# A change to a kernel

A Trainium2 kernel in Tile. Each change is traced through the code before it is run; then its result is given, and at the end why.

## The inputs

From the reference program:

~~~python
kernel_name = 'mk_seq_preln_d1_jaxref_r8_f7b0b5'
_drawn_inputs = setup_inputs
def setup_inputs(seed: int=0):
    np.random.seed(seed)
    _w = jnp.asarray
    def _L0_attn_setup():
        import jax, jax.numpy as jnp
        import numpy as np
        import math
        DIM, NHEAD, WINDOW = (128, 16, 128)
        DK = DIM // NHEAD
        key = jax.random.key(seed)
        k1, k2, k3 = jax.random.split(key, 3)
        x = jax.random.normal(k1, (4, 256, DIM), dtype=jnp.float32)
        w_qkv = jax.random.normal(k2, (3 * DIM, DIM), dtype=jnp.float32) * (1.0 / math.sqrt(DIM))
        w_proj = jax.random.normal(k3, (DIM, DIM), dtype=jnp.float32) * (1.0 / math.sqrt(DIM))
        return {'x': x, 'w_qkv': w_qkv, 'w_proj': w_proj}
    _L0_attn_in = _L0_attn_setup()
    def _L0_ffn_setup():
        import jax, jax.numpy as jnp
        import numpy as np
        TOPK = 8
        BN_EPS = 1e-05
        key = jax.random.key(seed)
        ks = jax.random.split(key, 5)
        b, n, d = (2, 128, 128)
        h, nk, kd = (8, 32, 128)
        ne = nk * nk
        scale = 0.02
        return {'inputs': jax.random.normal(ks[0], (b, n, d), jnp.float32), 'gamma': jnp.ones((d,), jnp.float32), 'beta': jnp.zeros((d,), jnp.float32), 'w_q': jax.random.normal(ks[1], (2 * h * kd, d), jnp.float32) * scale, 'keys': jax.random.normal(ks[2], (h, nk, 2, kd), jnp.float32) * scale, 'key_in': jax.random.normal(ks[3], (ne, d), jnp.float32) * scale, 'key_out': jax.random.normal(ks[4], (ne, d), jnp.float32) * scale}
    _L0_ffn_in = _L0_ffn_setup()
    _d = {'L0_attn_x': _L0_attn_in['x'], 'L0_attn_w_qkv': _L0_attn_in['w_qkv'], 'L0_attn_w_proj': _L0_attn_in['w_proj'], 'L0_ffn_gamma': _L0_ffn_in['gamma'], 'L0_ffn_beta': _L0_ffn_in['beta'], 'L0_ffn_w_q': _L0_ffn_in['w_q'], 'L0_ffn_keys': _L0_ffn_in['keys'], 'L0_ffn_key_in': _L0_ffn_in['key_in'], 'L0_ffn_key_out': _L0_ffn_in['key_out']}
    _x0 = _d['L0_attn_x']
    _d['L0_attn_x'] = jax.random.normal(jax.random.fold_in(jax.random.key(seed), 1), (16, 512, 128), dtype=_x0.dtype)
    del _x0
    return _d
def setup_inputs(seed=0):
    import zlib
    import numpy as np
    out = dict(_drawn_inputs(seed))
    spreads = {'L0_ffn_gamma': (1.0, 0.6), 'L0_ffn_beta': (0.0, 0.8)}
    factors = {'L0_ffn_w_q': 8.0, 'L0_ffn_keys': 8.0, 'L0_ffn_key_in': 8.0, 'L0_ffn_key_out': 8.0}
    for name, (base, spread) in spreads.items():
        noise = np.random.default_rng([zlib.crc32(name.encode()), seed]).standard_normal(out[name].shape)
        drawn = base * np.exp(spread * noise) if base else spread * noise
        out[name] = jnp.asarray(drawn.astype(out[name].dtype))
    for name, factor in factors.items():
        out[name] = (out[name] * factor).astype(out[name].dtype)
    return out
~~~

## The kernel

This version passes the check below.

~~~python
import math
from contextlib import ExitStack
import concourse.bass as bass
import concourse.tile as tile
from concourse import mybir
from concourse._compat import with_exitstack
from concourse.masks import make_identity
F32 = mybir.dt.float32
BF16 = mybir.dt.bfloat16
I32 = mybir.dt.int32
U32 = mybir.dt.uint32
AF = mybir.ActivationFunctionType
ALU = mybir.AluOpType
AX = mybir.AxisListType
PSUM = bass.MemoryType.PSUM
P = 128
EPS = 1e-5
MASKED = 1e9
HIGHEST = 3.4028234663852886e38
LOWEST = -HIGHEST
def bc(ap, axis, n):
    ap = ap.unsqueeze(axis)
    shape = list(ap.shape)
    shape[axis] = n
    return ap.to_broadcast(shape)
def together(*steps):
    steps = list(steps)
    while steps:
        steps = [s for s in steps if next(s, steps) is not steps]
@with_exitstack
def kernel_body(
    ctx: ExitStack,
    tc: tile.TileContext,
    x: bass.AP,
    w_qkv: bass.AP,
    w_proj: bass.AP,
    gamma: bass.AP,
    beta: bass.AP,
    w_q: bass.AP,
    keys: bass.AP,
    key_in: bass.AP,
    key_out: bass.AP,
    out: bass.AP,
):
    nc = tc.nc
    B, T, D = x.shape
    NH = 16
    DK = D // NH
    NQ = T // P
    NG = NH // 4
    H, NK = keys.shape[0], keys.shape[1]
    NE = NK * NK
    NBLK = NE // P
    TOPK = 8
    CH = 4
    NCH = B // CH
    const = ctx.enter_context(tc.tile_pool(name="const", bufs=1))
    keep = ctx.enter_context(tc.tile_pool(name="keep", bufs=1))
    w_qkv_sb = const.tile([P, 3, D], F32, name="w_qkv_sb")
    nc.scalar.dma_start(w_qkv_sb, w_qkv.rearrange("(c o) d -> o c d", o=P))
    w_proj_sb = const.tile([P, D], F32, name="w_proj_sb")
    nc.scalar.dma_start(w_proj_sb, w_proj)
    xs = []
    for b in range(B):
        t = keep.tile([P, NQ, D], F32, name=f"x_{b}")
        nc.sync.dma_start(t, x[b].rearrange("(t p) d -> p t d", p=P))
        xs.append(t)
    gb = const.tile([P, 2], F32, name="gb")
    nc.scalar.dma_start(gb[:, 0:1], gamma.unsqueeze(1))
    nc.scalar.dma_start(gb[:, 1:2], beta.unsqueeze(1))
    key_out_sb = const.tile([P, NBLK, D], F32, name="key_out_sb")
    nc.scalar.dma_start(key_out_sb, key_out.rearrange("(c p) d -> p c d", p=P))
    ident = const.tile([P, P], F32, name="ident")
    make_identity(nc, ident)
    ident_bf = const.tile([P, P], BF16, name="ident_bf")
    nc.vector.tensor_copy(ident_bf, ident)
    eps = const.tile([P, 1], F32, name="eps")
    nc.gpsimd.memset(eps, EPS)
    band_f = const.tile([P, 2, P], F32, name="band_f")
    nc.gpsimd.memset(band_f, 0.0)
    for i, sign in ((0, 1), (1, -1)):
        nc.gpsimd.affine_select(
            out=band_f[:, i], in_=band_f[:, i], compare_op=ALU.is_ge, fill=-MASKED,
            base=0, pattern=[[sign, P]], channel_multiplier=-sign,
        )
    band = const.tile([P, 2, P], BF16, name="band")
    nc.vector.tensor_copy(band, band_f)
    sel = const.tile([P, 2, NK, NK], BF16, name="sel")
    for v in range(2):
        nc.vector.tensor_tensor(
            sel[:, v],
            bc(ident_bf[:, 64 * v : 64 * v + 32], 2, NK),
            bc(ident_bf[:, 64 * v + 32 : 64 * v + 64], 1, NK),
            ALU.add,
        )
    iota_i = const.tile([P, NK, TOPK], I32, name="iota_i")
    nc.gpsimd.iota(iota_i, pattern=[[1, NK], [0, TOPK]], base=0, channel_multiplier=0)
    iota = const.tile([P, NK, TOPK], BF16, name="iota")
    nc.vector.tensor_copy(iota, iota_i)
    rank_i = const.tile([P, H, TOPK], I32, name="rank_i")
    nc.gpsimd.iota(rank_i, pattern=[[0, H], [-1, TOPK]], base=TOPK, channel_multiplier=0)
    rank = const.tile([P, H, TOPK], BF16, name="rank")
    nc.vector.tensor_copy(rank, rank_i)
    wqT = const.tile([P, D], F32, name="wqT")
    wkT = const.tile([P, D], F32, name="wkT")
    wvT = const.tile([P, D], F32, name="wvT")
    wprojT = const.tile([P, D], F32, name="wprojT")
    key_inT = const.tile([P, NE], F32, name="key_inT")
    wsim = const.tile([P, H * 2 * NK], F32, name="wsim")
    with tc.tile_pool(name="prep", bufs=1) as prep, tc.tile_pool(
        name="prep_ps", bufs=2, space=PSUM
    ) as prep_ps:
        wt_ps = prep_ps.tile([P, 4, P], F32, tag="pp", name="wt_ps")
        for c in range(3):
            nc.tensor.transpose(wt_ps[:, c], w_qkv_sb[:, c], ident)
        nc.tensor.transpose(wt_ps[:, 3], w_proj_sb, ident)
        nc.vector.tensor_copy(wqT, wt_ps[:, 0])
        nc.vector.tensor_copy(wkT, wt_ps[:, 1])
        nc.vector.tensor_copy(wvT, wt_ps[:, 2])
        nc.vector.tensor_copy(wprojT, wt_ps[:, 3])
        key_in_sb = prep.tile([P, NBLK, D], F32, name="key_in_sb")
        nc.scalar.dma_start(key_in_sb, key_in.rearrange("(c p) d -> p c d", p=P))
        keys_sb = prep.tile([P, 2, 2, D], F32, name="keys_sb")
        nc.scalar.dma_start(
            keys_sb.rearrange("q c p d -> q c (p d)"),
            keys.rearrange("(c a) k p d -> (a k) c (p d)", c=2),
        )
        w_q_sb = prep.tile([P, 2 * H, D], F32, name="w_q_sb")
        nc.scalar.dma_start(w_q_sb, w_q.rearrange("(c k) d -> k c d", k=P))
        for half in range(2):
            ki_ps = prep_ps.tile([P, 4, P], F32, tag="pp", name=f"ki_ps_{half}")
            for c in range(4):
                nc.tensor.transpose(ki_ps[:, c], key_in_sb[:, 4 * half + c], ident)
            nc.scalar.copy(
                key_inT[:, 512 * half : 512 * half + 512],
                ki_ps.rearrange("p c e -> p (c e)"),
            )
        keysT = prep.tile([P, 2, 2, P], F32, name="keysT")
        kt_ps = prep_ps.tile([P, 4, P], F32, tag="pp", name="kt_ps")
        for c in range(2):
            for s in range(2):
                nc.tensor.transpose(kt_ps[:, 2 * c + s], keys_sb[:, c, s], ident)
        nc.vector.tensor_copy(keysT.rearrange("p c s k -> p (c s) k"), kt_ps)
        ws_ps = prep_ps.tile([P, H * 2 * NK], F32, tag="pp", name="ws_ps")
        for h in range(H):
            for s in range(2):
                col = (2 * h + s) * NK
                nc.tensor.matmul(
                    ws_ps[:, col : col + NK],
                    lhsT=w_q_sb[:, s * H + h],
                    rhs=keysT[:, h // 4, s, (h % 4) * NK : (h % 4 + 1) * NK],
                    start=True,
                    stop=True,
                )
        nc.vector.tensor_copy(wsim, ws_ps)
    far = ctx.enter_context(tc.tile_pool(name="far", bufs=1, space=bass.MemoryType.DRAM))
    xT = [far.tile([P, T], F32, name=f"xT_{b}") for b in range(B)]
    bn_st = keep.tile([P, B, 6], F32, name="bn_st")
    out_v = out.rearrange("b (t p) d -> b p t d", p=P)
    with ExitStack() as at:
        ln = at.enter_context(tc.tile_pool(name="ln", bufs=2))
        fix = at.enter_context(tc.tile_pool(name="fix", bufs=1))
        w2 = at.enter_context(tc.tile_pool(name="w2", bufs=2))
        w3 = at.enter_context(tc.tile_pool(name="w3", bufs=3))
        dr = at.enter_context(tc.tile_pool(name="dr", bufs=2, space=bass.MemoryType.DRAM))
        ps_s = at.enter_context(tc.tile_pool(name="ps_s", bufs=2, space=PSUM))
        ps_e = at.enter_context(tc.tile_pool(name="ps_e", bufs=2, space=PSUM))
        ps_m = at.enter_context(tc.tile_pool(name="ps_m", bufs=2, space=PSUM))
        VW = 32
        vaug = []
        for i in range(3):
            v = fix.tile([P, NQ, NH, VW], F32, name=f"vaug_{i}")
            nc.gpsimd.memset(v, 0.0)
            nc.gpsimd.memset(v[:, :, :, DK : DK + 1], 1.0)
            vaug.append(v)
        NR = 96
        NU, NBUF = B * NG, 6
        qst, kst = [], []
        for i in range(NBUF):
            q = fix.tile([P, 4, T], BF16, name=f"qst_{i}")
            nc.gpsimd.memset(q, 0.0)
            qst.append(q)
            k = fix.tile([P, 4, T], BF16, name=f"kst_{i}")
            nc.vector.memset(k, 1.0)
            kst.append(k)
        pieced = {}
        attns = {}
        def ln_stats(c, name):
            mv = ln.tile([P, CH * NQ, 2], F32, tag=f"mv{name}", name=f"mv{name}_{c}")
            for i in range(CH * NQ):
                st = ln.tile([P, 6], F32, tag="st", name=f"st{name}_{c}_{i}", bufs=4)
                nc.vector.bn_stats(st, xs[c * CH + i // NQ][:, i % NQ])
                nc.vector.bn_aggr(mv[:, i], st)
            rstd = ln.tile([P, CH * NQ], F32, tag=f"rs{name}", name=f"rs{name}_{c}")
            nc.scalar.activation(rstd, mv[:, :, 1], AF.Sqrt, bias=eps)
            nc.vector.reciprocal(rstd, rstd)
            return mv, rstd
        def normalised_T(b, mv, rstd, dst, tag):
            xn = w2.tile([P, NQ, D], F32, tag="xn", name=f"{tag}_{b}")
            for t in range(NQ):
                i = (b % CH) * NQ + t
                nc.vector.tensor_scalar(
                    xn[:, t], xs[b][:, t], mv[:, i, 0:1], rstd[:, i : i + 1],
                    ALU.subtract, ALU.mult,
                )
            ps = ps_m.tile([P, NQ, P], F32, tag="m", name=f"{tag}_ps_{b}")
            for t in range(NQ):
                nc.tensor.transpose(ps[:, t], xn[:, t], ident)
            nc.scalar.copy(dst, ps.rearrange("p t q -> p (t q)"))
        def pieces(full, dst, n):
            rest = w2.tile([P, T], F32, tag="rest", name=f"rest_{n}")
            nc.gpsimd.tensor_copy(dst[:, 0], full)
            nc.gpsimd.tensor_tensor(rest, full, dst[:, 0], ALU.subtract)
            nc.gpsimd.tensor_copy(dst[:, 1], rest)
            nc.gpsimd.tensor_tensor(dst[:, 2], rest, dst[:, 1], ALU.subtract)
        def prepare(b, mv, rstd):
            xnT = w2.tile([P, T], F32, tag="xnT", name=f"xnT_{b}")
            normalised_T(b, mv, rstd, xnT, "xn")
            yield
            yield
            for what, w in (("q", wqT), ("k", wkT)):
                ps = ps_m.tile([P, T], F32, tag="m", name=f"{what}_ps_{b}")
                nc.tensor.matmul(ps, lhsT=w, rhs=xnT, start=True, stop=True)
                full = w2.tile([P, T], F32, tag="full", name=f"{what}f_{b}")
                nc.scalar.mul(full, ps, 1.0 / math.sqrt(DK) if what == "q" else 1.0)
                yield
                yield
                pc = w2.tile([P, 3, T], BF16, tag="pc", name=f"{what}p_{b}")
                pieces(full, pc, f"{what}_{b}")
                via = dr.tile([3, P, T], BF16, tag=f"{what}v", name=f"{what}v_{b}")
                nc.sync.dma_start(via.rearrange("s c t -> c s t"), pc)
                pieced[what, b] = via
                yield
            va = vaug[b % 3]
            v_ps = ps_m.tile([P, NQ, NH, DK], F32, tag="m", name=f"v_ps_{b}")
            for t in range(NQ):
                nc.tensor.matmul(
                    v_ps[:, t].rearrange("p h k -> p (h k)"),
                    lhsT=xnT[:, t * P : (t + 1) * P], rhs=wvT, start=True, stop=True,
                )
            nc.vector.tensor_copy(va[:, :, :, 0:DK], v_ps)
            yield
        def lay(n):
            b, g = divmod(n, NG)
            for what, st in (("q", qst[n % NBUF]), ("k", kst[n % NBUF])):
                src = pieced[what, b].rearrange("s (h d) t -> s d h t", d=DK)
                for i in range(3):
                    for j in range(3):
                        r = (3 * i + j) * DK
                        nc.sync.dma_start(
                            st[r : r + DK], src[i if what == "q" else j, :, 4 * g : 4 * g + 4]
                        )
        def near(t):
            return [u for u in (t - 1, t, t + 1) if 0 <= u < NQ]
        def greatest(n):
            q, k = qst[n % NBUF], kst[n % NBUF]
            top = w2.tile([P, NQ, 4], F32, tag="mx", name=f"mx_{n}")
            for t in range(NQ):
                us = near(t)
                k0, w = us[0] * P, len(us) * P
                for h in range(4):
                    s_ps = ps_s.tile([P, 3, P], F32, tag="s", name=f"s_ps_{n}_{t}_{h}")
                    nc.tensor.matmul(
                        s_ps[:, 0:3:2] if len(us) == 3 else s_ps[:, int(t == 0)],
                        lhsT=ident_bf, rhs=band if len(us) == 3 else band[:, int(t == 0)],
                        start=True, stop=False, skip_group_check=True,
                    )
                    s = s_ps.rearrange("p u k -> p (u k)")[:, 0:w]
                    nc.tensor.matmul(
                        s, lhsT=q[0:NR, h, t * P : (t + 1) * P], rhs=k[0:NR, h, k0 : k0 + w],
                        start=False, stop=True, skip_group_check=True,
                    )
                    nc.vector.tensor_reduce(top[:, t, h : h + 1], s, AX.X, ALU.max)
                yield
            mp = w2.tile([P, NQ, 3, 4], BF16, tag="mp", name=f"mp_{n}")
            rest = w2.tile([P, NQ, 4], F32, tag="mr", name=f"mr_{n}")
            nc.vector.tensor_scalar_mul(mp[:, :, 0], top, -1.0)
            nc.vector.scalar_tensor_tensor(
                rest, top, -1.0, mp[:, :, 0], ALU.mult, ALU.subtract
            )
            nc.vector.tensor_copy(mp[:, :, 1], rest)
            nc.vector.tensor_tensor(mp[:, :, 2], rest, mp[:, :, 1], ALU.subtract)
            mT_ps = ps_m.tile([12, NQ, P], BF16, tag="m", name=f"mT_ps_{n}")
            for t in range(NQ):
                nc.tensor.transpose(
                    mT_ps[:, t], mp[:, t].rearrange("p s h -> p (s h)"), ident_bf
                )
            mT = w2.tile([12, T], BF16, tag="mT", name=f"mT_{n}")
            nc.scalar.copy(mT, mT_ps.rearrange("r t q -> r (t q)"))
            for i in range(3):
                nc.sync.dma_start(q[NR + i : NR + i + 1], mT[4 * i : 4 * i + 4])
        def attend(n):
            b, g = divmod(n, NG)
            q, k, va = qst[n % NBUF], kst[n % NBUF], vaug[b % 3]
            if g == 0:
                attns[b] = w2.tile([P, NQ, NH, DK], F32, tag="attn", name=f"attn_{b}")
            attn = attns[b]
            o_ps = ps_m.tile([P, T], F32, tag="m", name=f"o_ps_{n}")
            for u in range(NQ):
                ts = near(u)
                q0, w = ts[0] * P, len(ts) * P
                pT = w3.tile([P, 4, 3 * P], F32, tag="pT", name=f"pT_{n}_{u}")
                for pair in range(2):
                    e_ps = ps_e.tile([P, 2, T], F32, tag="e", name=f"e_ps_{n}_{u}_{pair}")
                    for j in range(2):
                        nc.tensor.matmul(
                            e_ps[:, j, 0:w],
                            lhsT=k[:, 2 * pair + j, u * P : (u + 1) * P],
                            rhs=q[:, 2 * pair + j, q0 : q0 + w], start=True, stop=True,
                        )
                    nc.scalar.activation(
                        pT[:, 2 * pair : 2 * pair + 2, 0:w], e_ps[:, :, 0:w], AF.Exp
                    )
                for t in ts:
                    if t != u:
                        side = pT[:, :, (t - ts[0]) * P : (t - ts[0] + 1) * P]
                        sign = 1 if t < u else -1
                        nc.gpsimd.affine_select(
                            out=side, in_=side, compare_op=ALU.is_ge, fill=0.0, base=0,
                            pattern=[[0, 4], [sign, P]], channel_multiplier=-sign,
                        )
                for j in range(4):
                    nc.tensor.matmul(
                        o_ps[32 * j : 32 * j + 32, q0 : q0 + w], lhsT=va[:, u, 4 * g + j],
                        rhs=pT[:, j, 0:w], start=u == 0, stop=u == NQ - 1,
                        skip_group_check=True,
                    )
                yield
            oT = w2.tile([P, T], F32, tag="oT", name=f"oT_{n}")
            nc.scalar.copy(oT, o_ps)
            t_ps = ps_m.tile([P, NQ, 4, VW], F32, tag="m", name=f"t_ps_{n}")
            for t in range(NQ):
                nc.tensor.transpose(
                    t_ps[:, t].rearrange("p j k -> p (j k)"), oT[:, t * P : (t + 1) * P], ident
                )
            rec = w2.tile([P, NQ, 4], F32, tag="rec", name=f"rec_{n}")
            nc.vector.reciprocal(rec, t_ps[:, :, :, DK])
            nc.vector.tensor_tensor(
                attn[:, :, 4 * g : 4 * g + 4], t_ps[:, :, :, 0:DK], bc(rec, 3, DK), ALU.mult
            )
            if g < NG - 1:
                return
            a_ps = ps_m.tile([P, NQ, P], F32, tag="m", name=f"a_ps_{b}")
            for t in range(NQ):
                nc.tensor.transpose(a_ps[:, t], attn[:, t].rearrange("p h k -> p (h k)"), ident)
            aT = w2.tile([P, T], F32, tag="aT", name=f"aT_{b}")
            nc.scalar.copy(aT, a_ps.rearrange("p t q -> p (t q)"))
            y_ps = ps_m.tile([P, NQ, D], F32, tag="m", name=f"y_ps_{b}")
            for t in range(NQ):
                nc.tensor.matmul(
                    y_ps[:, t], lhsT=aT[:, t * P : (t + 1) * P], rhs=wprojT, start=True, stop=True
                )
            nc.vector.tensor_add(xs[b], y_ps, xs[b])
        def second_norm(c):
            mv, rstd = ln_stats(c, "b")
            for b in range(c * CH, (c + 1) * CH):
                t = w2.tile([P, T], F32, tag="xnT", name=f"xiT_{b}")
                normalised_T(b, mv, rstd, t, "xi")
                nc.vector.bn_stats(bn_st[:, b], t)
                nc.sync.dma_start(xT[b], t)
        AHEAD, LAID = 2, 4
        norms = {0: ln_stats(0, "a")}
        preparing = iter(())
        for n in range(-2 * NG, NU):
            b, g = n // NG, n % NG
            if g == 0 and b + 2 < B:
                preparing = prepare(b + 2, *norms[(b + 2) // CH])
            if g == 1 and b % CH == CH - 3 and b > 0 and b // CH + 1 < NCH:
                norms[b // CH + 1] = ln_stats(b // CH + 1, "a")
            steps = []
            if n >= 0:
                steps.append(attend(n))
            if 0 <= n + AHEAD < NU:
                steps.append(greatest(n + AHEAD))
            together(*steps, (x for x, _ in zip(preparing, range(2 if g else 4))))
            if g == NG - 1:
                together(preparing)
            if 0 <= n + LAID < NU:
                lay(n + LAID)
            if g == NG - 1 and b % CH == CH - 2 and b > CH:
                second_norm(b // CH - 1)
        second_norm(NCH - 1)
    bn_mv = const.tile([P, 2], F32, name="bn_mv")
    nc.vector.bn_aggr(bn_mv, bn_st.rearrange("p b s -> p (b s)"))
    bn_a = const.tile([P, 1], F32, name="bn_a")
    nc.scalar.activation(bn_a, bn_mv[:, 1:2], AF.Sqrt, bias=eps)
    nc.vector.reciprocal(bn_a, bn_a)
    nc.vector.tensor_mul(bn_a, bn_a, gb[:, 0:1])
    b1 = ctx.enter_context(tc.tile_pool(name="b1", bufs=1))
    b2 = ctx.enter_context(tc.tile_pool(name="b2", bufs=2))
    b3 = ctx.enter_context(tc.tile_pool(name="b3", bufs=3))
    wp = ctx.enter_context(tc.tile_pool(name="wp", bufs=3))
    ps_d = ctx.enter_context(tc.tile_pool(name="ps_d", bufs=2, space=PSUM))
    ps_w = ctx.enter_context(tc.tile_pool(name="ps_w", bufs=2, space=PSUM))
    ps_x = ctx.enter_context(tc.tile_pool(name="ps_x", bufs=2, space=PSUM))
    RUNS = ((0, 1, 8, 0), (1, 1, 4, 8), (2, 2, 2, 12), (4, 4, 1, 16))
    NC = 20
    NPAIR = H // 2
    PROD = 2
    HP = P // 2
    half_8 = const.tile([P, 1], F32, name="half_8")
    nc.gpsimd.memset(half_8, TOPK + 0.5)
    never = const.tile([P, P], BF16, name="never")
    nc.vector.tensor_scalar_mul(never, ident, -(2.0**40))
    def begin(b):
        xt = b2.tile([P, T], F32, tag="xt", name=f"xt_{b}")
        nc.sync.dma_start(xt, xT[b])
        xb = b2.tile([P, T], F32, tag="xb", name=f"xb_{b}")
        nc.vector.tensor_scalar(xb, xt, bn_mv[:, 0:1], bn_a, ALU.subtract, ALU.mult)
        nc.scalar.activation(xb, xb, AF.Identity, bias=gb[:, 1:2])
        pcs = []
        for c in range(PROD, NPAIR):
            s_ps = ps_x.tile([P, T], F32, tag="x", name=f"simT_ps_{b}_{c}")
            nc.tensor.matmul(
                s_ps, lhsT=wsim[:, c * P : (c + 1) * P], rhs=xb, start=True, stop=True
            )
            full = b2.tile([P, T], F32, tag="full", name=f"simT_{b}_{c}")
            nc.scalar.copy(full, s_ps)
            pc = b3.tile([P, 3, T], BF16, tag=f"pc{c}", name=f"pc_{b}_{c}")
            rest = b2.tile([P, T], F32, tag="rest", name=f"rest_{b}_{c}")
            nc.gpsimd.tensor_copy(pc[:, 0], full)
            nc.gpsimd.tensor_tensor(rest, full, pc[:, 0], ALU.subtract)
            nc.gpsimd.tensor_copy(pc[:, 1], rest)
            nc.gpsimd.tensor_tensor(pc[:, 2], rest, pc[:, 1], ALU.subtract)
            pcs.append(pc)
        gel = b2.tile([P, NBLK, T], F32, tag="gel", name=f"gel_{b}")
        for c in range(NBLK):
            d_ps = ps_x.tile([P, T], F32, tag="x", name=f"dn_ps_{b}_{c}")
            nc.tensor.matmul(
                d_ps, lhsT=key_inT[:, c * P : (c + 1) * P], rhs=xt, start=True, stop=True
            )
            nc.scalar.activation(gel[:, c], d_ps, AF.Gelu)
        tc.keep_in_program_order(
            nc.scalar.preload_act_table_set("natural_log_exp_and_others")
        )
        o_sb = b2.tile([P, NQ, D], F32, tag="o_sb", name=f"o_sb_{b}")
        return xb, pcs, gel, o_sb
    def routing(b, t, xb, routed):
        n = f"{b}_{t}"
        sim_ps = ps_x.tile([P, 2 * H, NK], F32, tag="x", name=f"sim_ps_{n}")
        nc.tensor.matmul(
            sim_ps.rearrange("p c k -> p (c k)"), lhsT=xb[:, t * P : (t + 1) * P], rhs=wsim,
            start=True, stop=True,
        )
        sim = b2.tile([P, 2 * H, NK], F32, tag="sim", name=f"sim_{n}")
        nc.scalar.copy(sim, sim_ps)
        top = b2.tile([P, 2 * H, TOPK], F32, tag="top", name=f"top_{n}")
        idx = b2.tile([P, 2 * H, TOPK], U32, tag="idx", name=f"idx_{n}")
        yield
        for c in range(2 * H):
            nc.vector.max(top[:, c], sim[:, c])
        top_v = top.rearrange("p (h s) k -> p h s k", s=2)
        cand = b2.tile([P, H, NC], F32, tag="cand", name=f"cand_{n}")
        for a, na, nb, at in RUNS:
            nc.gpsimd.tensor_tensor(
                cand[:, :, at : at + na * nb].rearrange("p h (a b) -> p h a b", b=nb),
                bc(top_v[:, :, 0, a : a + na], 3, nb), bc(top_v[:, :, 1, 0:nb], 2, na), ALU.add,
            )
        yield
        for c in range(2 * H):
            nc.vector.max_index(idx[:, c], top[:, c], sim[:, c])
            if c % 8 == 7:
                yield
        best = b2.tile([P, H, TOPK], F32, tag="best", name=f"best_{n}")
        left = b2.tile([P, H, NC], F32, tag="left", name=f"left_{n}")
        for h in range(H):
            nc.vector.max(best[:, h], cand[:, h])
        z = b2.tile([P, H, TOPK], F32, tag="z", name=f"z_{n}")
        nc.gpsimd.tensor_tensor(z, best, bc(best[:, :, 0], 2, TOPK), ALU.subtract)
        nc.scalar.activation(z, z, AF.Exp)
        zs = b2.tile([P, H], F32, tag="zs", name=f"zs_{n}")
        for h in range(H):
            nc.vector.match_replace(left[:, h], best[:, h], cand[:, h], LOWEST)
        yield
        chosen = b2.tile([P, H, NC], BF16, tag="chosen", name=f"chosen_{n}")
        nc.vector.tensor_single_scalar(chosen, left, LOWEST, ALU.is_equal)
        code = b2.tile([P, H, 2, TOPK], BF16, tag="code", name=f"code_{n}")
        with nc.allow_low_precision(reason="whole numbers up to 8"):
            for a, na, nb, at in RUNS[:3]:
                nc.vector.tensor_reduce(
                    code[:, :, 0, a : a + na],
                    chosen[:, :, at : at + na * nb].rearrange("p h (a b) -> p h a b", b=nb),
                    AX.X, ALU.add,
                )
        a, na, nb, at = RUNS[3]
        nc.gpsimd.tensor_copy(code[:, :, 0, a : a + na], chosen[:, :, at : at + na])
        nc.gpsimd.tensor_copy(code[:, :, 1], rank)
        idx_f = b2.tile([P, 2 * H, TOPK], BF16, tag="idx_f", name=f"idx_f_{n}")
        nc.vector.tensor_copy(idx_f, idx)
        nc.vector.tensor_reduce(zs, z, AX.X, ALU.add)
        nc.scalar.activation(zs, zs, AF.Ln)
        off = b2.tile([P, H, 2], F32, tag="off", name=f"off_{n}")
        nc.gpsimd.tensor_scalar_mul(off, top_v[:, :, :, 0], -1.0)
        nc.gpsimd.tensor_tensor(off[:, :, 0], off[:, :, 0], zs, ALU.subtract)
        both = b2.tile([P, H], F32, tag="both", name=f"both_{n}", bufs=4)
        nc.gpsimd.tensor_tensor(both, off[:, :, 0], off[:, :, 1], ALU.add)
        yield
        ex = b3.tile([P, 4 * PROD, NK], F32, tag="ex", name=f"ex_{n}")
        for c in range(4 * PROD):
            nc.scalar.activation(ex[:, c], sim[:, c], AF.Exp, bias=off[:, c // 2, c % 2 : c % 2 + 1])
        hot = b2.tile([P, 2 * H, NK, TOPK], BF16, tag="hot", name=f"hot_{n}")
        for part in range(2):
            cs = slice(part * H, part * H + H)
            nc.vector.tensor_tensor(hot[:, cs], bc(iota, 1, H), bc(idx_f[:, cs], 2, NK), ALU.is_equal)
            nc.vector.tensor_tensor(
                hot[:, cs], hot[:, cs],
                bc(code.rearrange("p h s a -> p (h s) a")[:, cs], 2, NK), ALU.mult,
            )
            yield
        hot_v = hot.rearrange("p c k a -> p (c k) a")
        kc_ps = ps_x.tile([P, H // 2, P], F32, tag="x", name=f"kc_ps_{n}")
        for c in range(H // 2):
            for a in range(TOPK):
                nc.tensor.matmul(
                    kc_ps[:, c], lhsT=hot_v[:, c * P : (c + 1) * P, a], rhs=ident_bf,
                    start=c == a == 0, stop=c == H // 2 - 1 and a == TOPK - 1,
                    skip_group_check=True,
                )
            if c % 2:
                yield
        kT = b3.tile([P, H // 2, P], BF16, tag="kcT", name=f"kcT_{n}")
        nc.scalar.copy(kT, kc_ps)
        routed.append((ex, both, kT))
    HB = NBLK // 2
    HI = NK // 2
    def experts(b, t, pcs, gel, routed, o_sb):
        ex, both, kT = routed[0]
        n = f"{b}_{t}"
        ts = slice(t * P, t * P + P)
        ex_v = ex.rearrange("p (h s) k -> p h s k", s=2)
        units = []
        for half in range(2):
            for c in range(PROD):
                units += [(half, c), (half, c + PROD)]
        w_ps = {}
        def keyed(ps, c, half, what, start, stop):
            for v in range(2):
                rows = slice(v * HP, v * HP + HP)
                nc.tensor.matmul(
                    ps[:, v], lhsT=what[rows],
                    rhs=sel[rows, v, half * HI : half * HI + HI].rearrange("p i j -> p (i j)"),
                    start=start, stop=stop,
                )
        def first(u):
            half, c = units[u]
            m = f"{n}_{u}"
            d_ps = ps_d.tile([P, 2, 512], F32, tag="d", name=f"d_ps_{m}")
            keyed(d_ps, c, half, kT[:, c], True, True)
            if c >= PROD:
                out = wp.tile([P, 2, 512], BF16, tag="no", name=f"no_{m}")
                nc.scalar.activation(out, d_ps, AF.Relu, bias=half_8, scale=-1.0)
                return out
            e = wp.tile([P, 2, HI, NK], F32, tag="e", name=f"e_{m}")
            for v in range(2):
                h = 2 * c + v
                nc.gpsimd.tensor_tensor(
                    e[:, v], bc(ex_v[:, h, 0, half * HI : half * HI + HI], 2, NK),
                    bc(ex_v[:, h, 1], 1, HI), ALU.mult,
                )
            w = wp.tile([P, 2, 512], F32, tag="w", name=f"w_{m}", bufs=4)
            nc.vector.scalar_tensor_tensor(
                w, d_ps, TOPK + 0.5, e.rearrange("p v i j -> p v (i j)"), ALU.is_gt, ALU.mult
            )
            return w
        def second(u, out):
            half, c = units[u]
            if c < PROD:
                return out
            m = f"{n}_{u}"
            l_ps = ps_d.tile([P, 2, 512], F32, tag="d", name=f"l_ps_{m}")
            for i in range(3):
                keyed(l_ps, c, half, pcs[c - PROD][:, i, ts], i == 0, False)
            w = wp.tile([P, 2, 512], F32, tag="w", name=f"w_{m}", bufs=4)
            for v in range(2):
                nc.tensor.matmul(l_ps[:, v], lhsT=never, rhs=out[:, v], start=False, stop=True)
            for v in range(2):
                h = 2 * c + v
                nc.scalar.activation(w[:, v], l_ps[:, v], AF.Exp, bias=both[:, h : h + 1])
            return w
        def add(u, w):
            half, c = units[u]
            if half not in w_ps:
                w_ps[half] = ps_w.tile([P, HB, P], F32, tag="w", name=f"w_ps_{n}_{half}")
            last = u + 1 == len(units) or units[u + 1][0] != half
            one = u == 0 or units[u - 1][0] != half
            for v in range(2):
                for k in range(HB):
                    nc.tensor.matmul(
                        w_ps[half][:, k], lhsT=w[:, v, k * P : (k + 1) * P], rhs=ident,
                        start=one and v == k == 0, stop=last and v == 1 and k == HB - 1,
                        is_transpose=True, skip_group_check=True,
                    )
            if last:
                ks = slice(half * HB, half * HB + HB)
                nc.vector.tensor_tensor(g[:, ks], w_ps[half], gel[:, ks, ts], ALU.mult)
        g = b2.tile([P, NBLK, P], F32, tag="g", name=f"g_{n}")
        U = len(units)
        one, two = {}, {}
        for u in range(-2, U):
            if 0 <= u + 2 < U:
                one[u + 2] = first(u + 2)
            if 0 <= u + 1 < U:
                two[u + 1] = second(u + 1, one.pop(u + 1))
            if u >= 0:
                add(u, two.pop(u))
            yield
        yield
        up_ps = ps_x.tile([P, D], F32, tag="x", name=f"up_ps_{n}")
        for k in range(NBLK):
            nc.tensor.matmul(
                up_ps, lhsT=g[:, k], rhs=key_out_sb[:, k], start=k == 0, stop=k == NBLK - 1
            )
        yield
        yield
        nc.vector.tensor_add(o_sb[:, t], up_ps, xs[b][:, t])
        if t == NQ - 1:
            nc.sync.dma_start(out_v[b], o_sb)
    AHEAD = 2
    begun, found = {}, {}
    ending = iter(())
    for i in range(B * NQ + AHEAD):
        steps = [ending]
        j = i - AHEAD
        if j >= 0:
            b, t = divmod(j, NQ)
            xb, pcs, gel, o_sb = begun[b]
            ending = experts(b, t, pcs, gel, found.pop(j), o_sb)
            steps.append(x for x, _ in zip(ending, range(4 * PROD * NPAIR // 4 + 2)))
        if i < B * NQ:
            b, t = divmod(i, NQ)
            if t == 0:
                begun[b] = begin(b)
            found[i] = []
            steps.append(routing(b, t, begun[b][0], found[i]))
        together(*steps)
    together(ending)
_INS = [
    "L0_attn_x", "L0_attn_w_qkv", "L0_attn_w_proj", "L0_ffn_gamma", "L0_ffn_beta",
    "L0_ffn_w_q", "L0_ffn_keys", "L0_ffn_key_in", "L0_ffn_key_out",
]
_OUTS = [((16, 512, 128), "float32")]
def kernel(**inputs):
    import numpy as _np
    import concourse.bacc as _bacc
    import concourse.tile as _tile
    from concourse import mybir as _mybir
    from concourse.bass_utils import run_bass_kernel_spmd as _run
    nc = _bacc.Bacc("TRN2", target_bir_lowering=False, num_devices=1)
    arrays, args = {}, []
    for name in _INS:
        a = _np.ascontiguousarray(inputs[name])
        arrays[f"in_{name}_dram"] = a
        args.append(
            nc.dram_tensor(
                f"in_{name}_dram", a.shape, _mybir.dt.from_np(a.dtype), kind="ExternalInput"
            ).ap()
        )
    for i, (shape, dtype) in enumerate(_OUTS):
        dt = _mybir.dt.from_np(_np.dtype(dtype))
        args.append(nc.dram_tensor(f"out_{i}_dram", shape, dt, kind="ExternalOutput").ap())
    with _tile.TileContext(nc) as tc:
        kernel_body(tc, *args)
    r = _run(nc, [arrays], core_ids=[0])
    got = tuple(r.results[0][f"out_{i}_dram"] for i in range(len(_OUTS)))
    return got[0]
~~~

## The check

Each version is built for the chip and then run in the instruction-level simulator with its race detector on. The run must end, and the outputs must be finite and agree with the reference within bounds. A version can fail by a data race, a semaphore race, a deadlock, NaN or inf, wrong values, a read of memory that it has not written, or a refusal by the build. The simulator fills memory that was never written with NaN and refuses most reads of bytes that still belong to an earlier tile. Tile gives a tile its slot at its first write; tiles of one tag take their slots in the order in which the code first writes them, while other ready work may be reordered; a deadlock over slots is found when the kernel is built.

## Change 1, to the kernel above

~~~diff
--- before.py
+++ after.py
@@ -165,7 +165,12 @@
         dr = at.enter_context(tc.tile_pool(name="dr", bufs=2, space=bass.MemoryType.DRAM))
         ps_s = at.enter_context(tc.tile_pool(name="ps_s", bufs=2, space=PSUM))
         ps_e = at.enter_context(tc.tile_pool(name="ps_e", bufs=2, space=PSUM))
-        ps_m = at.enter_context(tc.tile_pool(name="ps_m", bufs=2, space=PSUM))
+        ps_o = at.enter_context(tc.tile_pool(name="ps_o", bufs=1, space=PSUM))
+        ps_m = at.enter_context(tc.tile_pool(name="ps_m", bufs=1, space=PSUM))
+        def mm(*args, **kw):
+            tc.keep_in_program_order(nc.tensor.matmul(*args, **kw))
+        def tr(out, in_, eye):
+            tc.keep_in_program_order(nc.tensor.transpose(out, in_, eye))
         VW = 32
         vaug = []
         for i in range(3):
@@ -183,18 +188,21 @@
             k = fix.tile([P, 4, T], BF16, name=f"kst_{i}")
             nc.vector.memset(k, 1.0)
             kst.append(k)
-        pieced = {}
-        attns = {}
-        def ln_stats(c, name):
+        pieced, attns, norms = {}, {}, {}
+        tops, probs, outs = {}, {}, {}
+        def ln_stats(c, name, into):
             mv = ln.tile([P, CH * NQ, 2], F32, tag=f"mv{name}", name=f"mv{name}_{c}")
             for i in range(CH * NQ):
                 st = ln.tile([P, 6], F32, tag="st", name=f"st{name}_{c}_{i}", bufs=4)
                 nc.vector.bn_stats(st, xs[c * CH + i // NQ][:, i % NQ])
                 nc.vector.bn_aggr(mv[:, i], st)
+                if i % NQ == NQ - 1:
+                    yield
             rstd = ln.tile([P, CH * NQ], F32, tag=f"rs{name}", name=f"rs{name}_{c}")
             nc.scalar.activation(rstd, mv[:, :, 1], AF.Sqrt, bias=eps)
             nc.vector.reciprocal(rstd, rstd)
-            return mv, rstd
+            into[c] = mv, rstd
+            yield
         def normalised_T(b, mv, rstd, dst, tag):
             xn = w2.tile([P, NQ, D], F32, tag="xn", name=f"{tag}_{b}")
             for t in range(NQ):
@@ -203,42 +211,44 @@
                     xn[:, t], xs[b][:, t], mv[:, i, 0:1], rstd[:, i : i + 1],
                     ALU.subtract, ALU.mult,
                 )
+            yield
             ps = ps_m.tile([P, NQ, P], F32, tag="m", name=f"{tag}_ps_{b}")
             for t in range(NQ):
-                nc.tensor.transpose(ps[:, t], xn[:, t], ident)
+                tr(ps[:, t], xn[:, t], ident)
             nc.scalar.copy(dst, ps.rearrange("p t q -> p (t q)"))
+            yield
         def pieces(full, dst, n):
             rest = w2.tile([P, T], F32, tag="rest", name=f"rest_{n}")
             nc.gpsimd.tensor_copy(dst[:, 0], full)
+            yield
             nc.gpsimd.tensor_tensor(rest, full, dst[:, 0], ALU.subtract)
+            yield
             nc.gpsimd.tensor_copy(dst[:, 1], rest)
+            yield
             nc.gpsimd.tensor_tensor(dst[:, 2], rest, dst[:, 1], ALU.subtract)
-        def prepare(b, mv, rstd):
+            yield
+        def prepare(b):
             xnT = w2.tile([P, T], F32, tag="xnT", name=f"xnT_{b}")
-            normalised_T(b, mv, rstd, xnT, "xn")
-            yield
-            yield
+            yield from normalised_T(b, *norms[b // CH], xnT, "xn")
             for what, w in (("q", wqT), ("k", wkT)):
                 ps = ps_m.tile([P, T], F32, tag="m", name=f"{what}_ps_{b}")
-                nc.tensor.matmul(ps, lhsT=w, rhs=xnT, start=True, stop=True)
+                mm(ps, lhsT=w, rhs=xnT, start=True, stop=True)
                 full = w2.tile([P, T], F32, tag="full", name=f"{what}f_{b}")
                 nc.scalar.mul(full, ps, 1.0 / math.sqrt(DK) if what == "q" else 1.0)
                 yield
-                yield
                 pc = w2.tile([P, 3, T], BF16, tag="pc", name=f"{what}p_{b}")
-                pieces(full, pc, f"{what}_{b}")
+                yield from pieces(full, pc, f"{what}_{b}")
                 via = dr.tile([3, P, T], BF16, tag=f"{what}v", name=f"{what}v_{b}")
                 nc.sync.dma_start(via.rearrange("s c t -> c s t"), pc)
                 pieced[what, b] = via
-                yield
             va = vaug[b % 3]
             v_ps = ps_m.tile([P, NQ, NH, DK], F32, tag="m", name=f"v_ps_{b}")
             for t in range(NQ):
-                nc.tensor.matmul(
+                mm(
                     v_ps[:, t].rearrange("p h k -> p (h k)"),
                     lhsT=xnT[:, t * P : (t + 1) * P], rhs=wvT, start=True, stop=True,
                 )
-            nc.vector.tensor_copy(va[:, :, :, 0:DK], v_ps)
+            nc.scalar.copy(va[:, :, :, 0:DK], v_ps)
             yield
         def lay(n):
             b, g = divmod(n, NG)
@@ -252,134 +262,155 @@
                         )
         def near(t):
             return [u for u in (t - 1, t, t + 1) if 0 <= u < NQ]
-        def greatest(n):
+        def greatest(n, t):
             q, k = qst[n % NBUF], kst[n % NBUF]
-            top = w2.tile([P, NQ, 4], F32, tag="mx", name=f"mx_{n}")
-            for t in range(NQ):
-                us = near(t)
-                k0, w = us[0] * P, len(us) * P
-                for h in range(4):
-                    s_ps = ps_s.tile([P, 3, P], F32, tag="s", name=f"s_ps_{n}_{t}_{h}")
-                    nc.tensor.matmul(
-                        s_ps[:, 0:3:2] if len(us) == 3 else s_ps[:, int(t == 0)],
-                        lhsT=ident_bf, rhs=band if len(us) == 3 else band[:, int(t == 0)],
-                        start=True, stop=False, skip_group_check=True,
-                    )
-                    s = s_ps.rearrange("p u k -> p (u k)")[:, 0:w]
-                    nc.tensor.matmul(
-                        s, lhsT=q[0:NR, h, t * P : (t + 1) * P], rhs=k[0:NR, h, k0 : k0 + w],
-                        start=False, stop=True, skip_group_check=True,
-                    )
-                    nc.vector.tensor_reduce(top[:, t, h : h + 1], s, AX.X, ALU.max)
-                yield
+            if t == 0:
+                tops[n] = w2.tile([P, NQ, 4], F32, tag="mx", name=f"mx_{n}")
+            us = near(t)
+            k0, w = us[0] * P, len(us) * P
+            for h in range(4):
+                s_ps = ps_s.tile([P, 3, P], F32, tag="s", name=f"s_ps_{n}_{t}_{h}")
+                mm(
+                    s_ps[:, 0:3:2] if len(us) == 3 else s_ps[:, int(t == 0)],
+                    lhsT=ident_bf, rhs=band if len(us) == 3 else band[:, int(t == 0)],
+                    start=True, stop=False, skip_group_check=True,
+                )
+                s = s_ps.rearrange("p u k -> p (u k)")[:, 0:w]
+                mm(
+                    s, lhsT=q[0:NR, h, t * P : (t + 1) * P], rhs=k[0:NR, h, k0 : k0 + w],
+                    start=False, stop=True, skip_group_check=True,
+                )
+                nc.vector.tensor_reduce(tops[n][:, t, h : h + 1], s, AX.X, ALU.max)
+        def greatest_pieces(n):
+            top = tops.pop(n)
             mp = w2.tile([P, NQ, 3, 4], BF16, tag="mp", name=f"mp_{n}")
             rest = w2.tile([P, NQ, 4], F32, tag="mr", name=f"mr_{n}")
-            nc.vector.tensor_scalar_mul(mp[:, :, 0], top, -1.0)
-            nc.vector.scalar_tensor_tensor(
-                rest, top, -1.0, mp[:, :, 0], ALU.mult, ALU.subtract
-            )
-            nc.vector.tensor_copy(mp[:, :, 1], rest)
-            nc.vector.tensor_tensor(mp[:, :, 2], rest, mp[:, :, 1], ALU.subtract)
+            nc.gpsimd.tensor_scalar_mul(rest, top, -1.0)
+            nc.gpsimd.tensor_copy(mp[:, :, 0], rest)
+            nc.gpsimd.tensor_tensor(rest, rest, mp[:, :, 0], ALU.subtract)
+            nc.gpsimd.tensor_copy(mp[:, :, 1], rest)
+            nc.gpsimd.tensor_tensor(mp[:, :, 2], rest, mp[:, :, 1], ALU.subtract)
+            tops[n] = mp
+        def greatest_rows(n):
+            mp = tops.pop(n)
             mT_ps = ps_m.tile([12, NQ, P], BF16, tag="m", name=f"mT_ps_{n}")
             for t in range(NQ):
-                nc.tensor.transpose(
-                    mT_ps[:, t], mp[:, t].rearrange("p s h -> p (s h)"), ident_bf
-                )
+                tr(mT_ps[:, t], mp[:, t].rearrange("p s h -> p (s h)"), ident_bf)
             mT = w2.tile([12, T], BF16, tag="mT", name=f"mT_{n}")
             nc.scalar.copy(mT, mT_ps.rearrange("r t q -> r (t q)"))
             for i in range(3):
-                nc.sync.dma_start(q[NR + i : NR + i + 1], mT[4 * i : 4 * i + 4])
-        def attend(n):
+                nc.sync.dma_start(qst[n % NBUF][NR + i : NR + i + 1], mT[4 * i : 4 * i + 4])
+        def exponentials(n, u):
+            q, k = qst[n % NBUF], kst[n % NBUF]
+            ts = near(u)
+            q0, w = ts[0] * P, len(ts) * P
+            pT = w3.tile([P, 4, 3 * P], F32, tag="pT", name=f"pT_{n}_{u}")
+            for pair in range(2):
+                e_ps = ps_e.tile([P, 2, T], F32, tag="e", name=f"e_ps_{n}_{u}_{pair}")
+                for j in range(2):
+                    mm(
+                        e_ps[:, j, 0:w], lhsT=k[:, 2 * pair + j, u * P : (u + 1) * P],
+                        rhs=q[:, 2 * pair + j, q0 : q0 + w], start=True, stop=True,
+                    )
+                nc.scalar.activation(
+                    pT[:, 2 * pair : 2 * pair + 2, 0:w], e_ps[:, :, 0:w], AF.Exp
+                )
+            for t in ts:
+                if t != u:
+                    side = pT[:, :, (t - ts[0]) * P : (t - ts[0] + 1) * P]
+                    sign = 1 if t < u else -1
+                    nc.gpsimd.affine_select(
+                        out=side, in_=side, compare_op=ALU.is_ge, fill=0.0, base=0,
+                        pattern=[[0, 4], [sign, P]], channel_multiplier=-sign,
+                    )
+            probs[n, u] = pT
+        def weigh(n, u):
             b, g = divmod(n, NG)
-            q, k, va = qst[n % NBUF], kst[n % NBUF], vaug[b % 3]
+            ts = near(u)
+            q0, w = ts[0] * P, len(ts) * P
+            pT = probs.pop((n, u))
+            if u == 0:
+                outs[n] = ps_o.tile([P, T], F32, tag="o", name=f"o_ps_{n}")
+            for j in range(4):
+                mm(
+                    outs[n][32 * j : 32 * j + 32, q0 : q0 + w], lhsT=vaug[b % 3][:, u, 4 * g + j],
+                    rhs=pT[:, j, 0:w], start=u == 0, stop=u == NQ - 1, skip_group_check=True,
+                )
+            if u == NQ - 1:
+                oT = w2.tile([P, T], F32, tag="oT", name=f"oT_{n}")
+                nc.scalar.copy(oT, outs[n])
+                outs[n] = oT
+        def divide(n):
+            b, g = divmod(n, NG)
+            oT = outs.pop(n)
             if g == 0:
                 attns[b] = w2.tile([P, NQ, NH, DK], F32, tag="attn", name=f"attn_{b}")
-            attn = attns[b]
-            o_ps = ps_m.tile([P, T], F32, tag="m", name=f"o_ps_{n}")
-            for u in range(NQ):
-                ts = near(u)
-                q0, w = ts[0] * P, len(ts) * P
-                pT = w3.tile([P, 4, 3 * P], F32, tag="pT", name=f"pT_{n}_{u}")
-                for pair in range(2):
-                    e_ps = ps_e.tile([P, 2, T], F32, tag="e", name=f"e_ps_{n}_{u}_{pair}")
-                    for j in range(2):
-                        nc.tensor.matmul(
-                            e_ps[:, j, 0:w],
-                            lhsT=k[:, 2 * pair + j, u * P : (u + 1) * P],
-                            rhs=q[:, 2 * pair + j, q0 : q0 + w], start=True, stop=True,
-                        )
-                    nc.scalar.activation(
-                        pT[:, 2 * pair : 2 * pair + 2, 0:w], e_ps[:, :, 0:w], AF.Exp
-                    )
-                for t in ts:
-                    if t != u:
-                        side = pT[:, :, (t - ts[0]) * P : (t - ts[0] + 1) * P]
-                        sign = 1 if t < u else -1
-                        nc.gpsimd.affine_select(
-                            out=side, in_=side, compare_op=ALU.is_ge, fill=0.0, base=0,
-                            pattern=[[0, 4], [sign, P]], channel_multiplier=-sign,
-                        )
-                for j in range(4):
-                    nc.tensor.matmul(
-                        o_ps[32 * j : 32 * j + 32, q0 : q0 + w], lhsT=va[:, u, 4 * g + j],
-                        rhs=pT[:, j, 0:w], start=u == 0, stop=u == NQ - 1,
-                        skip_group_check=True,
-                    )
-                yield
-            oT = w2.tile([P, T], F32, tag="oT", name=f"oT_{n}")
-            nc.scalar.copy(oT, o_ps)
             t_ps = ps_m.tile([P, NQ, 4, VW], F32, tag="m", name=f"t_ps_{n}")
             for t in range(NQ):
-                nc.tensor.transpose(
-                    t_ps[:, t].rearrange("p j k -> p (j k)"), oT[:, t * P : (t + 1) * P], ident
-                )
+                tr(t_ps[:, t].rearrange("p j k -> p (j k)"), oT[:, t * P : (t + 1) * P], ident)
             rec = w2.tile([P, NQ, 4], F32, tag="rec", name=f"rec_{n}")
             nc.vector.reciprocal(rec, t_ps[:, :, :, DK])
             nc.vector.tensor_tensor(
-                attn[:, :, 4 * g : 4 * g + 4], t_ps[:, :, :, 0:DK], bc(rec, 3, DK), ALU.mult
-            )
-            if g < NG - 1:
-                return
+                attns[b][:, :, 4 * g : 4 * g + 4], t_ps[:, :, :, 0:DK], bc(rec, 3, DK), ALU.mult
+            )
+        def project(b):
+            attn = attns.pop(b)
             a_ps = ps_m.tile([P, NQ, P], F32, tag="m", name=f"a_ps_{b}")
             for t in range(NQ):
-                nc.tensor.transpose(a_ps[:, t], attn[:, t].rearrange("p h k -> p (h k)"), ident)
+                tr(a_ps[:, t], attn[:, t].rearrange("p h k -> p (h k)"), ident)
             aT = w2.tile([P, T], F32, tag="aT", name=f"aT_{b}")
             nc.scalar.copy(aT, a_ps.rearrange("p t q -> p (t q)"))
+            yield
             y_ps = ps_m.tile([P, NQ, D], F32, tag="m", name=f"y_ps_{b}")
             for t in range(NQ):
-                nc.tensor.matmul(
-                    y_ps[:, t], lhsT=aT[:, t * P : (t + 1) * P], rhs=wprojT, start=True, stop=True
-                )
+                mm(y_ps[:, t], lhsT=aT[:, t * P : (t + 1) * P], rhs=wprojT, start=True, stop=True)
             nc.vector.tensor_add(xs[b], y_ps, xs[b])
         def second_norm(c):
-            mv, rstd = ln_stats(c, "b")
+            into = {}
+            yield from ln_stats(c, "b", into)
             for b in range(c * CH, (c + 1) * CH):
-                t = w2.tile([P, T], F32, tag="xnT", name=f"xiT_{b}")
-                normalised_T(b, mv, rstd, t, "xi")
+                t = w2.tile([P, T], F32, tag="xiT", name=f"xiT_{b}")
+                yield from normalised_T(b, *into[c], t, "xi")
                 nc.vector.bn_stats(bn_st[:, b], t)
                 nc.sync.dma_start(xT[b], t)
         AHEAD, LAID = 2, 4
-        norms = {0: ln_stats(0, "a")}
-        preparing = iter(())
-        for n in range(-2 * NG, NU):
-            b, g = n // NG, n % NG
-            if g == 0 and b + 2 < B:
-                preparing = prepare(b + 2, *norms[(b + 2) // CH])
-            if g == 1 and b % CH == CH - 3 and b > 0 and b // CH + 1 < NCH:
-                norms[b // CH + 1] = ln_stats(b // CH + 1, "a")
-            steps = []
-            if n >= 0:
-                steps.append(attend(n))
+        for _ in ln_stats(0, "a", norms):
+            pass
+        preparing, beside, ending = iter(()), iter(()), iter(())
+        for s in range(-2 * NG * NQ, (NU + 1) * NQ):
+            n, u = divmod(s, NQ)
+            b, g = divmod(n, NG)
+            if g == u == 0 and b + 2 < B:
+                preparing = prepare(b + 2)
+            if u == 0 and g == 1 and b >= 0 and b % CH == 1 and b // CH + 1 < NCH:
+                beside = ln_stats(b // CH + 1, "a", norms)
+            if u == 0 and g == 2 and b % CH == 0 and b >= CH:
+                beside = second_norm(b // CH - 1)
             if 0 <= n + AHEAD < NU:
-                steps.append(greatest(n + AHEAD))
-            together(*steps, (x for x, _ in zip(preparing, range(2 if g else 4))))
-            if g == NG - 1:
-                together(preparing)
-            if 0 <= n + LAID < NU:
+                greatest(n + AHEAD, u)
+            if 0 <= n < NU:
+                exponentials(n, u)
+            if 0 <= s - 1 < NU * NQ:
+                weigh(*divmod(s - 1, NQ))
+            if u == 0 and 0 <= n + AHEAD - 1 < NU:
+                greatest_pieces(n + AHEAD - 1)
+            if u == 1 and 0 <= n + AHEAD - 1 < NU:
+                greatest_rows(n + AHEAD - 1)
+            if u == 1 and 0 <= n - 1 < NU:
+                divide(n - 1)
+                if n % NG == 0:
+                    ending = project(n // NG - 1)
+            elif u > 1:
+                next(ending, None)
+            next(preparing, None)
+            if g == NG - 1 and u == NQ - 1:
+                for _ in preparing:
+                    pass
+            next(beside, None)
+            if u == NQ - 1 and 0 <= n + LAID < NU:
                 lay(n + LAID)
-            if g == NG - 1 and b % CH == CH - 2 and b > CH:
-                second_norm(b // CH - 1)
-        second_norm(NCH - 1)
+        for _ in second_norm(NCH - 1):
+            pass
     bn_mv = const.tile([P, 2], F32, name="bn_mv")
     nc.vector.bn_aggr(bn_mv, bn_st.rearrange("p b s -> p (b s)"))
     bn_a = const.tile([P, 1], F32, name="bn_a")
~~~

### Trace

1. Hunks in order.
 - Pools: `ps_m` goes from 2 slots to 1, and `ps_o` (1 slot) is new. `mm` and `tr` pin TensorE order.
 - `ln_stats` becomes a generator that stores `into[c]`. `normalised_T`, `pieces` and `prepare` gain or change yields. The copy into `va` moves to ScalarE.
 - `greatest` is split into per-block calls plus `greatest_pieces` (now GpSimd) and `greatest_rows`.
 - `attend` is split into `exponentials`, `weigh`, `divide` and `project`. The dicts `tops`, `probs` and `outs` carry tiles between calls.
 - `second_norm` becomes a generator with new tag `xiT`, writing `bn_st[:, b]` and `xT[b]`.
 - The driver loop runs over `s`, with three iterators: `preparing`, `beside`, `ending`.

2. PSUM space. `ps_s` tiles are 3*128*4 = 1536 B, one bank, times 2 = 2. `ps_e` tiles are 2*512*4 = 4096 B, two banks, times 2 = 4. `ps_o` takes 1 and `ps_m` takes 1 (2048 B). The sum is 8 banks, exactly the count the Trainium skill's PSUM page gives. It fits.

3. SBUF space. `const` is about 22 KiB and `keep` about 32.4 KiB. `vaug` is 3*8 = 24 KiB, and the twelve `qst`/`kst` tiles are 4 KiB each, 48 KiB. The large `w2` tags (xn, rest, xnT, full, pc, attn, mT, oT, aT, and the new xiT) come to about 40 KiB, and `pT` is 18 KiB. The total is about 185 KiB, well under 208 KiB.

4. Can one `ps_m` slot deadlock with pinned TensorE order? For example, `tr(a_ps...)` then `nc.scalar.copy(aT, a_ps...)` come before the `yield`. No two are live together in program order, so the next fill waits only on earlier reads. The `ps_o` tile is filled by `weigh(n, 0..3)` and copied to `oT` inside `weigh(n, 3)`, before `weigh(n+1, 0)` writes. It closes.

5. Accumulation in `o_ps`. At u=0 columns 0..255 are started, one quadrant per j. At u=1 columns 0..383 are written with start off, where 256..383 have clear bits and overwrite. Only `start=u == 0` clears, once per quadrant, and the bank is private. It closes.

6. Maxima. `greatest(m, 0..3)` runs at outer n=m-2, `greatest_pieces(m)` at n=m-1,u=0, `greatest_rows(m)` at n=m-1,u=1 and `exponentials(m, 0)` at n=m. Two "mx" tiles are live at once, matching 2 slots. For m=0 these are n=-2, -1, 0; for m=63 they are 61, 62, 63. GpSimd operands `rest`, `top` and `mp` are all SBUF, so the no-PSUM rule for GpSimd is kept. In `greatest_pieces`, `rest` is -top and then minus its bf16 part, the same pieces as before.

7. `pT`: `exponentials` at s and `weigh` at s-1 keep two live out of 3 slots. Trip s=256 does `weigh(63, 3)`; s=257 does `divide(63)` and sets `ending = project(15)`; u=2 and u=3 give its two calls, and it has one yield. `project(15)` finishes.

8. `prepare(b)` yields: 2 in `normalised_T`, then 1+4 for q, 1+4 for k, and 1 at the end, 13 in all. A batch has NG*NQ = 16 steps, and a drain runs at g=3,u=3. `lay(4b)` comes at outer 4b-4,u=3, after that drain. `pieced` is always present. `vaug[(b+2)%3]` is also read by `weigh(4b-1, 3)` at the first step of batch b, but `prepare` writes it on its 13th call, later in program order.

9. `norms`: at b=1,g=1,u=0 `beside` becomes `ln_stats(1, "a", norms)`. It yields four times in its loop (i=3,7,11,15), and call 5 stores `into[1]`, at g=2,u=0. `prepare(6)` first reads `norms[1]` at b=4; `prepare(4)` reads it at b=2,g=0,u=0. Both come after. It closes.

10. Does `second_norm` finish before `beside` is replaced? It starts under `if u == 0 and g == 2 and b % CH == 0 and b >= CH`, so first at b=4 with c=0. By call number:
 - calls 1 to 5: the five yields of `ln_stats`.
 - call 6: `xn` of batch 0; call 7: its transpose and copy.
 - call 8: `bn_stats(bn_st[:, 0])`, `dma_start(xT[0])`, and `xn` of batch 1; call 9: copy.
 - call 10: batch 1 stored, batch 2 `xn`; call 11: copy.
 - call 12: batch 2 stored, batch 3 `xn`, yield.
 - call 13: batch 3 copy.
 - call 14: `bn_stats(bn_st[:, 3])` and `dma_start(xT[3], t)`.
 Fourteen calls are needed.

11. Calls available: `next(beside, None)` runs once per step. From b=4,g=2,u=0 through g=3 that is 8 steps; b=5,g=0 adds 4, giving 12. At b=5,g=1,u=0 the test `b % CH == 1 and b // CH + 1 < NCH` reads 5%4 == 1 and 2 < 4, both true. `beside` is reassigned to `ln_stats(2, ...)` before that step's `next`. The old generator is dropped after call 12. Only `preparing` has a drain loop; `beside` has none. So `bn_st[:, 3]` and `xT[3]` are never written.

12. Other chunks. c=1 starts at b=8 and is replaced at b=9 (9//4+1 = 3 < 4), losing batch 7. c=2 starts at b=12; at b=13 the test is 4 < 4, false, so it runs to the end. c=3 is drained by the loop after the main one.

13. Who else writes those bytes? `xT[b]` has a single writer, in `second_norm`, and `bn_st` has no memset. Readers: `nc.vector.bn_aggr(bn_mv, bn_st...)` takes all 16 groups of six, including 3 and 7. `begin(3)` issues `nc.sync.dma_start(xt, xT[b])` on a DRAM tile with no writer. Both are reads of memory never written. If the simulator let them through, NaN would reach `bn_mv` and every output.

14. Ranking. The missing writes are certain on every schedule, because they are missing from the emitted program. PSUM space, slot order and operand rules close. The first failure should be reported as the unwritten read of `bn_st` columns or of tile `xT[3]`; NaN in the outputs is the second way the same fault could be named.

Verdict before the run: it reads memory that it has not written, or goes out of bounds (chance of passing: 2 in 100).

### Result

The version read memory that it had not written, or went out of bounds.

~~~text
RuntimeError: Attempt to read data for sbuf tensor bn_st_216 (id: 46) accessed memory that's partially uninitialized
~~~

## Trying a fix

Steps 10, 11 and 12 found it: the uninitialized part of `bn_st_216` is groups 3 and 7. A repair can run `second_norm`'s remaining calls before `beside = ln_stats(...)` replaces it; draining there keeps the interleaving. The other reassignment finds `ln_stats` finished, and `ending` completes.

~~~diff
--- before.py
+++ after.py
@@ -384,4 +384,6 @@
                 preparing = prepare(b + 2)
             if u == 0 and g == 1 and b >= 0 and b % CH == 1 and b // CH + 1 < NCH:
+                for _ in beside:
+                    pass
                 beside = ln_stats(b // CH + 1, "a", norms)
             if u == 0 and g == 2 and b % CH == 0 and b >= CH:
~~~

At b=5 and b=9 the drain emits calls 13 and 14, so `bn_st` and `xT` for batches 3 and 7 are written. At b=1 the iterator is empty. No tile or tag is added, and the `xn`, `xiT` and `m` slots are released by uses emitted earlier. The 13 yields and the projections before each chunk still fit. The remaining risk is a race or wrong value past the read that stopped the run; the traced slot orders make it small. Chance of passing: 90 in 100.

The patched version passed the check.

The run confirms that, with the drain, every read of `bn_st` and `xT` finds its bytes written and the outputs agree with the reference; the patched version was not run on a chip. The patch cures the fault: the two owed calls are now made. It gives up only their spacing over steps, at b=5 and b=9.

## Why change 1 failed

The rule, from the check's text, is that memory must be written before it is read. A generator emits only the instructions that its calls reach, so a writer dropped early is missing from the program, whatever the schedule. Before the change `second_norm` was a plain function, which ran to its end at each call.

A chip would be harmed (not run): the code emits no write, so leftover bytes enter the batch statistics and the inputs of batches 3 and 7.

The trace in hindsight. The forecast before the first run was right. Steps 10 and 11 decided it: fourteen calls needed, twelve available, and `beside` reassigned. Step 12's second loss, batch 7, recounts correctly, as does the survival of c=2.

The result confirms the unwritten `bn_st` read, one of the two reads that step 14 ranked first together. The missing `xT[3]` write that steps 11 and 13 add has the same cause, was not reached by the failing run, and is gone from the patched version. That version passing also supports the PSUM, slot and ordering closures of steps 2 to 8, in the simulator only.

To carry over. When a function that ran to completion becomes a generator advanced once per step, count the calls it needs against the steps before its variable is reassigned, for every chunk, and check that the remainder is chained or drained before its outputs are read.
